# A change to a kernel

A Trainium2 kernel in raw Bass. Each change is traced through the code before it is run; then its result is given, and at the end why.

## The inputs

From the reference program:

~~~python
kernel_name = 'mk_xattn_ffn_d2_seqx_r8_44d623'
~~~

The reference program's inputs, by name, type and shape:

~~~text
x: float32 [32, 128, 128]
ctx_1024: float32 [32, 120, 128]
L0_xattn_fm_w: float32 [8, 8]
L0_xattn_fm_b: float32 [8]
L0_xattn_fc_w: float32 [128, 256]
L0_xattn_fc_b: float32 [128]
L0_ffn_w_red: float32 [128, 16]
L0_ffn_wg: float32 [8, 16]
L0_ffn_w1: float32 [8, 128, 512]
L0_ffn_b1: float32 [8, 512]
L0_ffn_w2: float32 [8, 512, 128]
L0_ffn_b2: float32 [8, 128]
L1_xattn_ln_g: float32 [128]
L1_xattn_ln_b: float32 [128]
L1_xattn_cln_g: float32 [128]
L1_xattn_cln_b: float32 [128]
L1_xattn_Wq: float32 [128, 1024]
L1_xattn_Wkv: float32 [128, 128]
L1_xattn_Wo: float32 [1024, 128]
L1_xattn_Wff1: float32 [128, 1024]
L1_xattn_Wff2: float32 [512, 128]
L1_ffn_router_w: float32 [8, 128]
L1_ffn_w1: float32 [8, 128, 512]
L1_ffn_w2: float32 [8, 512, 128]
~~~

## The kernel

This version passes the check below. Parts that the changes do not touch are left out, as marked.

~~~python
from contextlib import ExitStack
import concourse.bass as bass
from concourse import mybir
F32 = mybir.dt.float32
BF16 = mybir.dt.bfloat16
U32 = mybir.dt.uint32
I32 = mybir.dt.int32
ALU = mybir.AluOpType
ACT = mybir.ActivationFunctionType
AX = mybir.AxisListType.X
B = 32
S = 128
D = 128
C = 120
H = 16
E = 8
F = 512
FC = F // 128
G = 4
HD0 = 8
HD1 = 64
EPS = 1e-5
OFF = -200.0
REGION = B * S + 128
DUMMY = E * REGION
# ... lines 26 to 28 left out
K_SIGN = K_SEL1 + (H // 2) * C
K_SCOL = K_SIGN + 512
K_IOTA8 = K_SCOL + 1
K_EOFF = K_IOTA8 + E
K_PART = K_EOFF + E
K_TILE = K_PART + 1
K_N = K_TILE + NT1 + 1
def reached(eng, sem, n):
    if isinstance(n, int) and n <= 0:
        return
    eng.wait_ge(sem, n)
def steps(eng, first, last, end, unroll, body):
    for i in range(-2, first):
        body(i, i % unroll)
    with eng.Fori(first, last + 2 - unroll, unroll) as i:
        for u in range(unroll):
            body(i + u if u else i, (first + u) % unroll)
    for i in range(last + 1, end + 1):
        body(i, i % unroll)
def alone(eng, tick, *waits):
    if all(isinstance(n, int) for _, n in waits):
        for sem, n in waits:
            reached(eng, sem, n)
        return
    for sem, n in waits:
        reached(eng, sem, n)
    eng.sem_inc(tick[eng.engine.name], 1)
def at_step(i, n):
    return isinstance(i, int) and i == n
def inside(i, shift, n=B):
    return not isinstance(i, int) or 0 <= i + shift < n
def build(nc, A):
    ctx = ExitStack()
    with ctx:
        def sb(name, shape, dt=F32):
            return ctx.enter_context(nc.sbuf_tensor(name, shape, dt))
        def sem(name):
            return ctx.enter_context(nc.semaphore(name))
        bank = [ctx.enter_context(nc.psum_tensor(f"bank{n}", [128, 512], F32)) for n in range(8)]
        xs = [nc.dram_tensor(f"sorted{n}", (DUMMY + 128, D), F32, kind="Internal").ap() for n in range(2)]
        ys = [nc.dram_tensor(f"expert_out{n}", (NT * 128, D), F32, kind="Internal").ap()
              for n, NT in enumerate((NT0, NT1))]
        cst = sb("cst", [128, K_N])
        x = sb("x_sb", [S, B, D])
        cx = sb("cx", [C, B, D])
        wz = sb("wz", [D, G, 128])
        wv0 = sb("wv0", [D, 128])
        zbias = sb("zbias", [128, 1])
        vbias = sb("vbias", [128, 128])
        fcw = sb("fcw", [128, 2, D])
        fcb = sb("fcb", [128, D])
        wred = sb("wred", [16, D])
        wg = sb("wg", [E, 16])
        wgn = sb("wgn", [E, 16])
        wgT = sb("wgT", [16, E])
        wsq = sb("wsq", [E, 4])
        halves = sb("halves", [128, 2])
        router = [sb(f"router{n}", [D, E]) for n in range(2)]
        w1 = sb("w1", [D, E, F])
        w2 = sb("w2", [128, E, FC, D])
        b1 = sb("b1", [128, E, F])
        b2 = sb("b2", [128, E, D])
        wq = sb("wq", [D, 1024])
        wk2 = sb("wk2", [D, 2, HD1])
        wv1 = sb("wv1", [D, HD1])
        wo = sb("wo", [128, 8, D])
        wf1 = sb("wf1", [D, 2, F])
        wf2 = sb("wf2", [128, FC, D])
        lnp = sb("lnp", [D, 4])
        identb = sb("identb", [128, 128], BF16)
        trib = sb("trib", [128, 128], BF16)
        oneb = sb("oneb", [128, 128], BF16)
        sel0 = sb("sel0", [128, G, C], BF16)
        sel1 = sb("sel1", [128, 8, C], BF16)
        zero = sb("zero", [128, D])
        ident = cst[:, K_ID:K_ID + 128]
        base = sb("base", [128, E])
        slot = sb("slot", [128, B, 2], U32)
        slotp = sb("slotp", [128, 2, 2], U32)
        gsum = sb("gsum", [128, B])
        gate = sb("gate", [128, 2, B])
        padidx = sb("padidx", [128, E], U32)
        tcnt = sb("tcnt", [128, 6, E])
        tint = sb("tint", [128, E], I32)
        trow = sb("trow", [1, 3, NT1])
        etab = sb("etab", [1, NT1 + 8], I32)
        rtab = sb("rtab", [1, NT1 + 8], I32)
        slotf = sb("slotf", [128, B, 2])
        slott = sb("slott", [128, 2, B, 2])
        mv = sb("mv", [128, 2, 2])
        mvc = sb("mvc", [128, 2, 2])
        st6 = sb("st6", [128, 3, 6])
        rst = sb("rst", [128, 2, 4])
        rstt = sb("rstt", [128, 4])
        mv1 = sb("mv1", [128, 2, 2])
        xn = sb("xn", [128, 2, D])
        cn = sb("cn", [C, 2, D])
        xcT = sb("xcT", [128, 2, 256])
        qf = sb("qf", [128, 2, 1024])
        kf = sb("kf", [128, 2, G * C])
        qb = sb("qb", [128, 2, 1024], BF16)
        kb = sb("kb", [128, 2, G * C], BF16)
        vz = sb("vz", [128, 128])
        v0 = sb("v0", [C, 2, H, 17])
        v1 = sb("v1", [C, 2, HD1 + 1])
        xpb = sb("xpb", [128, 2, D])
        mx = sb("mx", [128, 128], BF16)
        mT = sb("mT", [128, 128], BF16)
        PT = sb("PT", [C, 4, 512])
        rec = sb("rec", [128, H])
        on = sb("on", [128, 1024])
        oT = sb("oT", [128, 1024])
        sg = sb("sg", [128, 3, F])
        xr = sb("xr", [128, 2, D])
        xrT = sb("xrT", [128, 128])
        lgs = sb("lgs", [128, 8])
        top = sb("top", [128, 8])
        topi = sb("topi", [128, 8], U32)
        topf = sb("topf", [128, 2])
        hot = sb("hot", [128, 3, E], BF16)
        pos = sb("pos", [128, E])
        junk = sb("junk", [128, 8])
        junk2 = sb("junk2", [128, 8])
        slf = sb("slf", [128, 2])
        negm = sb("negm", [128, 1])
        yg = sb("yg", [128, 2, 2, D])
        xt = sb("xt", [128, 4, D])
        xtT = sb("xtT", [128, 2, 128])
        hb = sb("hb", [128, 2, F])
        hg = sb("hg", [128, 2, F])
        hT = sb("hT", [128, 2, F])
        yo = sb("yo", [128, 2, D])
        ld_cst, ld_x0, ld_x, ld_w0, ld_moe0 = (sem(n) for n in ("ld_cst", "ld_x0", "ld_x", "ld_w0", "ld_moe0"))
        ld_w1, ld_moe1 = sem("ld_w1"), sem("ld_moe1")
        made = sem("made")
        tick = {"DVE": sem("tick_vector"), "Pool": sem("tick_gpsimd")}
        made_p = sem("made_p")
        made_t = sem("made_t")
        with nc.Block() as block:
            @block.sync
            def _(sp):
                sp.dma_start(cst[:], A["cst"]).then_inc(ld_cst, 16)
                sp.dma_start(x[:, 0:2, :], A["x"][:, 0:2, :]).then_inc(ld_x0, 16)
                sp.dma_start(cx[:, 0:2, :], A["cx"][:, 0:2, :]).then_inc(ld_x0, 16)
                sp.dma_start(x[:, 2:B, :], A["x"][:, 2:B, :]).then_inc(ld_x, 16)
                sp.dma_start(cx[:, 2:B, :], A["cx"][:, 2:B, :]).then_inc(ld_x, 16)
                sp.dma_start(w1[:], A["w1_0"]).then_inc(ld_moe0, 16)
                sp.dma_start(w2[:], A["w2_0"]).then_inc(ld_moe0, 16)
                sp.dma_start(b1[:], A["b1"].partition_broadcast(128)).then_inc(ld_moe0, 16)
                sp.dma_start(b2[:], A["b2"].partition_broadcast(128)).then_inc(ld_moe0, 16)
            @block.scalar
            def _(act):
                for dst, src in ((wz[:], A["wz"]), (zbias[:], A["zb"]), (vbias[:], A["vb"].partition_broadcast(128)),
                                 (fcw[:], A["fcw"]), (fcb[:], A["fcb"].partition_broadcast(128)),
                                 (wred[:], A["wred"]), (wg[:], A["wg"])):
                    act.dma_start(dst, src).then_inc(ld_w0, 16)
                for dst, src in ((wq[:], A["wq"]), (wk2[:, 0, :], A["wk"]), (wk2[:, 1, :], A["wk"]), (wv1[:], A["wv"]),
                                 (wo[:], A["wo"]), (wf1[:], A["wf1"]), (wf2[:], A["wf2"]), (lnp[:], A["lnp"]),
                                 (router[1][:], A["router"])):
                    act.dma_start(dst, src).then_inc(ld_w1, 16)
            @block.vector
            def _(v):
                v.memset(zero[:], 0.0).then_inc(made, 1)
                v.memset(mx[:], 0.0).then_inc(made, 1)
                v.memset(halves[:, 0:1], -0.5).then_inc(made, 1)
                v.memset(halves[:, 1:2], 0.5).then_inc(made, 1)
                v.memset(v0[:, :, :, 16:17], 1.0).then_inc(made, 1)
                v.memset(v1[:, :, HD1:HD1 + 1], 1.0).then_inc(made, 1)
                v.wait_ge(ld_cst, 16)
                v.tensor_copy(identb[:], ident).then_inc(made, 1)
                v.tensor_copy(trib[:], cst[:, K_TRI:K_TRI + 128]).then_inc(made, 1)
                v.tensor_copy(oneb[:], cst[:, K_ONE:K_ONE + 128]).then_inc(made, 1)
                v.tensor_copy(sel0[:].rearrange("p a b -> p (a b)"), cst[:, K_SEL0:K_SEL0 + G * C]).then_inc(made, 1)
                v.tensor_copy(sel1[:].rearrange("p a b -> p (a b)"), cst[:, K_SEL1:K_SEL1 + 8 * C]).then_inc(made, 1)
                v.tensor_copy(base[:], cst[:, K_EOFF:K_EOFF + E]).then_inc(made, 1)
                v.wait_ge(ld_w0, 112)
                v.tensor_tensor(wz[:].rearrange("p g c -> p (g c)"), wz[:].rearrange("p g c -> p (g c)"),
                                cst[:, K_SIGN:K_SIGN + 512], ALU.mult).then_inc(made, 1)
                v.tensor_tensor(zbias[:], zbias[:], cst[:, K_SCOL:K_SCOL + 1], ALU.mult).then_inc(made, 1)
                v.wait_ge(made, 14)
                v.tensor_copy(wv0[:].rearrange("p (g j e) -> p g j e", g=G, j=4),
                              wz[:].rearrange("p g (j e) -> p g j e", j=4)[:, :, :, 0:HD0]).then_inc(made, 1)
                v.tensor_tensor_reduce(wgn[:], wg[:], wg[:], 1.0, 0.0, ALU.mult, ALU.add,
                                       wsq[:, 0:1]).then_inc(made, 1)
                v.wait_ge(made_p, 1)
                v.tensor_scalar(wsq[:, 2:3], wsq[:, 1:2], 1e-4, None, ALU.max).then_inc(made, 1)
                v.wait_ge(made, 17)
                v.reciprocal(wsq[:, 3:4], wsq[:, 2:3]).then_inc(made, 1)
                v.wait_ge(made, 18)
                v.tensor_scalar(wgn[:], wg[:], wsq[:, 3:4], None, ALU.mult).then_inc(made, 1)
                v.wait_ge(made_t, 1)
                v.tensor_copy(wgT[:], bank[0][0:16, 0:E]).then_inc(made, 1)
                v.wait_ge(made_t, 2)
                v.tensor_copy(router[0][:], bank[1][:, 0:E]).then_inc(made, 1)
            @block.gpsimd
            def _(pool):
                pool.wait_ge(made, 16)
                pool.tensor_tensor(wsq[:, 1:2], wsq[:, 0:1], halves[0:E, 1:2], ALU.pow).then_inc(made_p, 1)
            @block.tensor
            def _(pe):
                pe.wait_ge(made, 19)
                pe.transpose(bank[0][0:16, 0:E], wgn[:], ident[0:E, 0:E]).then_inc(made_t, 1)
                pe.wait_ge(made, 20)
                pe.matmul(bank[1][:, 0:E], wred[:], wgT[:], start=True, stop=True).then_inc(made_t, 1)
        def route(layer, v, p, b, sems, part):
            logits, ranks, totals = sems["logits"], sems["ranks"], sems["totals"]
            chain = sems["chain"]
            K = sems["K"]
            c0 = b * K
            def after(n):
                reached(v, chain, c0 + n)
            if part == 0:
                v.tensor_copy(lgs[:], logits).then_inc(chain, 1)
                alone(v, tick, (chain, c0 + 1))
                v.max(top[:], lgs[:]).then_inc(chain, 1)
                alone(v, tick, (chain, c0 + 2))
                v.max_index(topi[:], top[:], lgs[:]).then_inc(chain, 1)
                if layer == 0:
                    v.tensor_scalar(negm[:], top[:, 0:1], -1.0, None, ALU.mult).then_inc(chain, 1)
                else:
                    v.tensor_tensor(gsum[:, bass.ds(b, 1)], top[:, 1:2], top[:, 0:1],
                                    ALU.subtract).then_inc(chain, 1)
# ... lines 251 to 253 left out
                v.tensor_scalar(hot[:, 0, :], cst[:, K_IOTA8:K_IOTA8 + E], topf[:, 0:1], None,
                                ALU.is_equal).then_inc(chain, 1)
                if layer == 1:
                    v.tensor_scalar(hot[:, 1, :], cst[:, K_IOTA8:K_IOTA8 + E], topf[:, 1:2], None,
                                    ALU.is_equal).then_inc(chain, 1)
                    after(7)
                    v.tensor_tensor(hot[:, 2, :], hot[:, 0, :], hot[:, 1, :], ALU.add).then_inc(chain, 1)
            else:
                n = 6 if layer == 0 else 8
                v.tensor_tensor(pos[:], ranks, base[:], ALU.add).then_inc(chain, 1)
                after(n + 1)
                v.tensor_tensor_reduce(junk2[:], pos[:], hot[:, 0, :], 1.0, 0.0, ALU.mult, ALU.add,
                                       slf[:, 0:1]).then_inc(chain, 1)
                if layer == 1:
                    v.tensor_tensor_reduce(junk[:], pos[:], hot[:, 1, :], 1.0, 0.0, ALU.mult, ALU.add,
                                           slf[:, 1:2]).then_inc(chain, 1)
                v.tensor_tensor(base[:], base[:], totals, ALU.add).then_inc(chain, 1)
                n += 3 + layer
                after(n)
                reached(v, sems["kept"], b - 1)
                v.tensor_copy(slotp[:, p, 0:1 + layer], slf[:, 0:1 + layer]).then_inc(chain, 1)
        (x_stat, x_rstd, x_norm, tf_done, tf_out, zq_done, zk_done, zv_done, q_exp, k_exp, vz_done, v_exp,
         qk_cast, xpb_done) = (sem("a_" + n) for n in (
# ... lines 277 to 287 left out
        ROUTE0 = dict(logits=bank[6][:, 128:128 + E], ranks=bank[6][:, 256:256 + E],
                      totals=bank[6][:, 384:384 + E], chain=chain, kept=kept0, K=10)
        with nc.Block() as block:
            @block.tensor
            def _(pe):
                def body(i, p):
# ... lines 294 to 331 left out
                    def st(j):
                        for g in range(G):
                            o = bank[j][0:C, 128 * g:128 * g + 128]
                            pe.matmul(o, kf[32 * j:32 * j + 16, p, C * g:C * g + C],
                                      qf[32 * j:32 * j + 16, p, 128 * g:128 * g + 128], start=True, stop=False)
                            mm = pe.matmul(o, sel0[32 * j:32 * j + 32, g, :], mT[32 * j:32 * j + 32, :],
                                           start=False, stop=True)
                        mm.then_inc(st_done, 1)
                    def pv(j):
                        pe.wait_ge(p_exp, 4 * i + j + 1)
                        for g in range(G):
                            h = 4 * g + j
                            mm = pe.matmul(bank[7][:, 17 * h:17 * h + 17], PT[:, j, 128 * g:128 * g + 128],
                                           v0[:, p, h, :], start=True, stop=True)
                        mm.then_inc(pv_done, 1)
# ... lines 347 to 376 left out
                mtp = bank[5][:, 0:64].bitcast(BF16)
                steps(pe, 3, 28, B, 2, body)
            @block.scalar
            def _(act):
                def body(i, p):
                    q = 1 - p
                    if inside(i, 1):
                        act.wait_ge(tf_done, i + 2)
                        act.activation(xcT[:, q, 0:128 + C], bank[4][:, 0:128 + C], ACT.Copy).then_inc(tf_out, 1)
                        act.wait_ge(zq_done, i + 2)
                        act.activation(qf[:, q, 0:512], bank[6][:, :], ACT.Exp, bias=zbias[:]).then_inc(q_exp, 1)
                        act.wait_ge(zk_done, i + 2)
                        act.activation(kf[:, q, :], bank[5][:, 0:G * C], ACT.Exp, bias=zbias[:]).then_inc(k_exp, 1)
                        act.wait_ge(vz_done, i + 2)
                        zv = vz[0:C, :].rearrange("p (h e) -> p h e", e=HD0)
                        act.activation(v0[:, q, :, 0:HD0], zv, ACT.Exp).then_inc(v_exp, 1)
                        act.activation(v0[:, q, :, HD0:16], zv, ACT.Exp, scale=-1.0).then_inc(v_exp, 1)
                    if inside(i, 0):
                        for j in range(4):
                            act.wait_ge(st_done, 4 * i + j + 1)
                            reached(act, pv_done, 4 * i + j - 3)
                            act.activation(PT[:, j, :], bank[j][0:C, :], ACT.Exp,
                                           scale=float(D) ** -0.5).then_inc(p_exp, 1)
                            if j == 0 and inside(i, -1):
                                act.wait_ge(tr_done, i)
                                act.activation(xrT[:], bank[6][:, 0:128], ACT.Copy).then_inc(tr_out, 1)
                    elif inside(i, -1):
                        act.wait_ge(tr_done, i)
                        act.activation(xrT[:], bank[6][:, 0:128], ACT.Copy).then_inc(tr_out, 1)
                    if inside(i, -1):
                        act.wait_ge(chain, 10 * (i - 1) + 4)
                        act.activation(junk[:], lgs[:], ACT.Exp, bias=negm[:],
                                       accum_out=gsum[:, bass.ds(i - 1, 1)]).then_inc(gexp, 1)
                    if inside(i, 0):
                        act.wait_ge(ot_done, i + 1)
                        act.activation(oT[:, 0:256], bank[5][:, 0:256], ACT.Copy).then_inc(ot_out, 1)
                steps(act, 3, 28, B, 2, body)
            @block.vector
            def _(v):
                def body(i, p):
# ... lines 417 to 435 left out
                    if inside(i, 2):
                        if at_step(i, -2):
                            v.wait_ge(ld_x0, 32)
                            v.wait_ge(made, 21)
                        elif at_step(i, 0):
                            v.wait_ge(ld_x, 32)
                        v.bn_stats(st6[:, 0, :], x[:, bass.ds(i + 2, 1), :].rearrange("p b d -> p (b d)")).then_inc(x_stat, 1)
# ... lines 443 to 472 left out
                def norm_r(i, q):
                    v.wait_ge(xr_rstd, 2 * i)
                    if inside(i, -3):
                        v.wait_ge(scat[q], 8 * (i - 1 - q))
                    v.tensor_scalar(xr[:, q, :], x[:, bass.ds(i - 1, 1), :].rearrange("p b d -> p (b d)"),
                                    mv1[:, q, 0:1], rst[:, q, 1:2], ALU.subtract, ALU.mult).then_inc(xr_norm, 1)
                steps(v, 3, 28, B, 2, body)
            @block.gpsimd
            def _(pool):
                def body(i, p):
                    q = 1 - p
                    if inside(i, 1):
                        alone(pool, tick, (q_exp, i + 2))
                        pool.tensor_copy(qb[:, q, 0:512], qf[:, q, 0:512]).then_inc(qk_cast, 1)
                        alone(pool, tick, (k_exp, i + 2))
                        pool.tensor_copy(kb[:, q, :], kf[:, q, :]).then_inc(qk_cast, 1)
                        reached(pool, x1_done, i)
                        pool.tensor_tensor(xpb[:, q, :], x[:, bass.ds(i + 1, 1), :].rearrange("p b d -> p (b d)"),
                                           fcb[:], ALU.add).then_inc(xpb_done, 1)
                    if inside(i, 2):
                        if at_step(i, -2):
                            pool.wait_ge(ld_x0, 32)
                        elif at_step(i, 0):
                            pool.wait_ge(ld_x, 32)
                        reached(pool, tf_done, i + 1)
                        pool.tensor_copy(cn[:, p, :], cx[:, bass.ds(i + 2, 1), :].rearrange(
                            "p b d -> p (b d)")).then_inc(c_copy, 1)
                        alone(pool, tick, (x_stat, 2 * (i + 2) + 2), (x_norm, i + 1))
                        pool.tensor_scalar(rstt[:, 0:1], mv[:, p, 1:2], EPS, None, ALU.add).then_inc(x_rstd, 1)
                        pool.wait_ge(x_rstd, 2 * (i + 2) + 1)
                        pool.tensor_tensor(rst[:, p, 0:1], rstt[:, 0:1], halves[:, 0:1], ALU.pow).then_inc(x_rstd, 1)
                    if inside(i, -1):
                        alone(pool, tick, (chain, 10 * i))
                        pool.tensor_copy(slot[:, bass.ds(i - 1, 1), 0:1].rearrange("p a b -> p (a b)"),
                                         slotp[:, q, 0:1]).then_inc(kept0, 1)
                        pool.indirect_dma_start(xs[0], bass.IndirectOffsetOnAxis(ap=slotp[:, q, 0:1], axis=0),
                                                xr[:, q, :], None).then_inc(scat[q], 16)
                    if inside(i, 0):
                        alone(pool, tick, (xr_stat, 2 * i + 2))
                        pool.tensor_scalar(rstt[:, 1:2], mv1[:, p, 1:2], EPS, None, ALU.add).then_inc(xr_rstd, 1)
                        pool.wait_ge(xr_rstd, 2 * i + 1)
                        pool.tensor_tensor(rst[:, p, 1:2], rstt[:, 1:2], halves[:, 0:1], ALU.pow).then_inc(xr_rstd, 1)
                steps(pool, 3, 28, B, 2, body)
        def table_and_pads(layer, NT, tag):
            tab, pads = sem(tag + "tab"), sem(tag + "pads")
            gt = sem(tag + "gates")
            ge = sem(tag + "gate_exp")
            with nc.Block() as block:
                @block.vector
                def _(v):
                    count = [0]
                    def step(ins):
                        count[0] += 1
                        ins.then_inc(tab, 1)
                        v.wait_ge(tab, count[0])
                    n, tl, cum, dd = (tcnt[:, k, :] for k in range(4))
                    step(v.tensor_scalar(pos[:], base[:], cst[:, K_PART:K_PART + 1], None, ALU.add))
                    step(v.tensor_copy(padidx[:], pos[:]))
                    v.memset(junk[:], 1.0).then_inc(gt, 1)
                    step(v.tensor_tensor(n, base[:], cst[:, K_EOFF:K_EOFF + E], ALU.subtract))
                    step(v.tensor_scalar(n, n, 127.0, None, ALU.add))
                    step(v.tensor_copy(tint[:], n))
                    step(v.tensor_scalar(tint[:], tint[:], 7, None, ALU.arith_shift_right))
                    step(v.tensor_copy(tl, tint[:]))
                    v.wait_ge(gt, 1)
                    step(v.tensor_tensor_scan(cum, junk[:], tl, 0.0, ALU.mult, ALU.add))
                    step(v.tensor_scalar(dd, tl, -128.0, float(REGION), ALU.mult, ALU.add))
                    t = cst[0:1, K_TILE:K_TILE + NT]
                    ex, row, s1 = (trow[:, k, 0:NT] for k in range(3))
                    step(v.memset(ex, 0.0))
                    step(v.tensor_scalar(row, t, 128.0, None, ALU.mult))
                    for e in range(E):
                        step(v.scalar_tensor_tensor(out=ex, in0=t, scalar=cum[0:1, e:e + 1], in1=ex,
                                                    op0=ALU.is_ge, op1=ALU.add))
                        step(v.tensor_scalar(s1, t, cum[0:1, e:e + 1], dd[0:1, e:e + 1], ALU.is_ge, ALU.mult))
                        step(v.tensor_tensor(row, row, s1, ALU.add))
                    step(v.tensor_scalar(s1, ex, float(E - 1), None, ALU.min))
                    step(v.tensor_copy(etab[:, 0:NT], s1))
                    step(v.tensor_scalar(s1, row, float(DUMMY), None, ALU.min))
                    step(v.tensor_copy(rtab[:, 0:NT], s1))
                    dl, diff = tcnt[:, 4, :], tcnt[:, 5, :]
                    step(v.tensor_tensor(dl, cum, tl, ALU.subtract))
                    step(v.scalar_tensor_tensor(out=dl, in0=dl, scalar=128.0, in1=cst[:, K_EOFF:K_EOFF + E],
                                                op0=ALU.mult, op1=ALU.subtract))
                    step(v.tensor_tensor(diff[:, 1:E], dl[:, 1:E], dl[:, 0:E - 1], ALU.subtract))
                    part = slice(0, 1 + layer)
                    step(v.tensor_copy(slotf[:, :, part], slot[:, :, part]))
                    step(v.tensor_copy(slott[:, 1, :, part], slotf[:, :, part]))
                    for e in range(1, E):
                        step(v.tensor_scalar(slott[:, 0, :, part], slotf[:, :, part], float(e * REGION),
                                             diff[:, e:e + 1], ALU.is_ge, ALU.mult))
                        step(v.tensor_tensor(slott[:, 1, :, part], slott[:, 1, :, part], slott[:, 0, :, part], ALU.add))
                    step(v.tensor_copy(slot[:, :, part], slott[:, 1, :, part]))
                    step(v.tensor_copy(base[:], cst[:, K_EOFF:K_EOFF + E]))
                    if layer == 0:
                        step(v.reciprocal(gate[:, 0, :], gsum[:]))
                    else:
                        v.wait_ge(ge, 1)
                        step(v.tensor_scalar(gsum[:], gate[:, 1, :], 1.0, None, ALU.add))
                        step(v.reciprocal(gate[:, 0, :], gsum[:]))
                        step(v.tensor_tensor(gate[:, 1, :], gate[:, 1, :], gate[:, 0, :], ALU.mult))
                if layer == 1:
                    @block.scalar
                    def _(act):
                        act.activation(gate[:, 1, :], gsum[:], ACT.Exp).then_inc(ge, 1)
                @block.gpsimd
                def _(pool):
                    pool.dma_start(xs[layer][DUMMY:DUMMY + 128, :], zero[:]).then_inc(pads, 16)
                    pool.wait_ge(tab, 2)
                    for e in range(E):
                        pool.indirect_dma_start(xs[layer], bass.IndirectOffsetOnAxis(ap=padidx[:, e:e + 1], axis=0),
                                                zero[:], None).then_inc(pads, 16)
                    pool.wait_ge(pads, 16 * (E + 1))
                    if layer == 0:
                        for q in range(2):
                            pool.wait_ge(scat[q], 8 * B)
                    else:
                        for q in range(2):
                            pool.wait_ge(scat2[q], 16 * B)
        table_and_pads(0, NT0, "t0_")
        def experts(layer, NT, tag):
            last = NT - 3
            x_in = [sem(f"{tag}x_in{k}") for k in range(4)]
            y_out = [sem(f"{tag}y_out{k}") for k in range(2)]
            (t_done, t_out, h_done, hb_done, g_done, ht_done, ht_out, y_done, y_sb) = (
                sem(tag + n) for n in ("t_done", "t_out", "h_done", "hb_done", "g_done", "ht_done", "ht_out",
                                       "y_done", "y_sb"))
            ld = (ld_moe0, 64) if layer == 0 else (ld_moe1, 32)
            with nc.Block() as block:
                @block.sync
                def _(sp):
                    def body(t, k):
                        if inside(t, 2, NT):
                            k2 = (k + 2) % 4
                            r = sp.value_load(rtab[0:1, bass.ds(t + 2, 1)], min_val=0, max_val=DUMMY)
                            reached(sp, t_done, t - 1)
                            sp.dma_start(xt[:, k2, :], xs[layer][bass.ds(r, 128), :]).then_inc(x_in[k2], 16)
                        if inside(t, -1, NT):
                            k1 = (k - 1) % 2
                            sp.wait_ge(y_sb, t)
                            sp.dma_start(ys[layer][bass.ds((t - 1) * 128, 128), :], yo[:, k1, :]).then_inc(y_out[k1], 16)
                    steps(sp, 5, last, NT, 4, body)
                    for k in range(2):
                        sp.wait_ge(y_out[k], 16 * len(range(k, NT, 2)))
                @block.tensor
                def _(pe):
                    def body(t, k):
                        p = k % 2
                        if inside(t, 2, NT):
                            k2 = (k + 2) % 4
                            pe.wait_ge(x_in[k2], 4 * (t + 2 - k2) + 16)
                            reached(pe, t_out, t + 1)
                            pe.transpose(bank[6 + p][:, 0:128], xt[:, k2, :], ident).then_inc(t_done, 1)
                        if inside(t, 1, NT):
                            if at_step(t, -1):
                                pe.wait_ge(*ld)
                            e = pe.value_load(etab[0:1, bass.ds(t + 1, 1)], min_val=0, max_val=E - 1)
                            reached(pe, (hb_done if layer == 0 else g_done), t)
                            pe.wait_ge(t_out, t + 2)
                            pe.matmul(bank[1 - p][:, :], xtT[:, 1 - p, :],
                                      w1[:].rearrange("p e f -> p (e f)")[:, bass.ds(e * F, F)],
                                      start=True, stop=True).then_inc(h_done, 1)
                        if inside(t, -1, NT):
                            e = pe.value_load(etab[0:1, bass.ds(t - 1, 1)], min_val=0, max_val=E - 1)
                            pe.wait_ge(ht_out, t)
                            reached(pe, y_sb, t - 2)
                            for c in range(FC):
                                mm = pe.matmul(bank[5 - p][:, 0:D], hT[:, 1 - p, 128 * c:128 * c + 128],
                                               w2[:].rearrange("p e c d -> p (e c d)")[:, bass.ds(e * F + c * D, D)],
                                               start=(c == 0), stop=(c == FC - 1))
                            mm.then_inc(y_done, 1)
                        if inside(t, 0, NT):
                            pe.wait_ge(g_done, t + 1)
                            reached(pe, ht_out, t - 1)
                            for c in range(FC):
                                mm = pe.transpose(bank[2 + p][:, 128 * c:128 * c + 128],
                                                  hg[:, p, 128 * c:128 * c + 128], ident)
                            mm.then_inc(ht_done, 1)
                    steps(pe, 5, last, NT, 4, body)
                @block.scalar
                def _(act):
                    def body(t, k):
                        p = k % 2
                        if inside(t, 2, NT):
                            act.wait_ge(t_done, t + 3)
                            reached(act, h_done, t + 1)
                            act.activation(xtT[:, p, :], bank[6 + p][:, 0:128], ACT.Copy).then_inc(t_out, 1)
                        if inside(t, 1, NT):
                            reached(act, ht_done, t)
                            if layer == 0:
                                act.wait_ge(hb_done, t + 2)
                                act.activation(hg[:, 1 - p, :], hb[:, 1 - p, :], ACT.Gelu).then_inc(g_done, 1)
                            else:
                                act.wait_ge(h_done, t + 2)
                                act.activation(hg[:, 1 - p, :], bank[1 - p][:, :], ACT.Gelu).then_inc(g_done, 1)
                    steps(act, 5, last, NT, 4, body)
                @block.vector
                def _(v):
                    def body(t, k):
                        p = k % 2
                        if inside(t, 1, NT) and layer == 0:
                            if at_step(t, -1):
                                v.wait_ge(ld_moe0, 64)
                            e = v.value_load(etab[0:1, bass.ds(t + 1, 1)], min_val=0, max_val=E - 1)
                            reached(v, g_done, t)
                            v.wait_ge(h_done, t + 2)
                            v.tensor_tensor(hb[:, 1 - p, :], bank[1 - p][:, :],
                                            b1[:].rearrange("p e f -> p (e f)")[:, bass.ds(e * F, F)],
                                            ALU.add).then_inc(hb_done, 1)
                        if inside(t, -1, NT):
                            if layer == 0:
                                e = v.value_load(etab[0:1, bass.ds(t - 1, 1)], min_val=0, max_val=E - 1)
                            v.wait_ge(y_done, t)
                            if inside(t, -3, NT):
                                v.wait_ge(y_out[1 - p], 8 * (t - 1 - (1 - p)))
                            if layer == 0:
                                v.tensor_tensor(yo[:, 1 - p, :], bank[5 - p][:, 0:D],
                                                b2[:].rearrange("p e d -> p (e d)")[:, bass.ds(e * D, D)],
                                                ALU.add).then_inc(y_sb, 1)
                            else:
                                v.tensor_copy(yo[:, 1 - p, :], bank[5 - p][:, 0:D]).then_inc(y_sb, 1)
                        if inside(t, 0, NT):
                            v.wait_ge(ht_done, t + 1)
                            reached(v, y_done, t - 1)
                            v.tensor_copy(hT[:, p, :], bank[2 + p][:, :]).then_inc(ht_out, 1)
                    steps(v, 5, last, NT, 4, body)
        experts(0, NT0, "e0_")
        scat2 = [sem(f"b_scat{p}") for p in range(2)]
        gidx = sb("gidx", [128, 2, 2], U32)
        gi_done, gi2_done = sem("gi_done"), sem("gi2_done")
        gath = [sem(f"b_gath{p}") for p in range(2)]
        (x2_done, x_stat, c_stat, x_rstd, x_norm, c_norm, tf_done, tf_out, q_done, q_out, kv_done, kv_out,
         qk_cast) = (sem("b_" + n) for n in (
             "x2_done", "x_stat", "c_stat", "x_rstd", "x_norm", "c_norm", "tf_done", "tf_out", "q_done", "q_out",
             "kv_done", "kv_out", "qk_cast"))
        q_out_v = sem("b_q_out_v")
        (sm_done, max_done, mt_done, mt_out, st_done, p_exp, pv_done, rec_done, on_done, ot_done, ot_out,
         ff_done, g_exp, s_step, x3_done, acc_done) = (sem("b_" + n) for n in (
             "sm_done", "max_done", "mt_done", "mt_out", "st_done", "p_exp", "pv_done", "rec_done", "on_done",
             "ot_done", "ot_out", "ff_done", "g_exp", "s_step", "x3_done", "acc_done"))
        ot_out_v = sem("b_ot_out_v")
        (xr_stat, xr_rstd, xr_norm, tr_done, tr_out, lg_done, rk_done, chain) = (sem("b_" + n) for n in (
            "xr_stat", "xr_rstd", "xr_norm", "tr_done", "tr_out", "lg_done", "rk_done", "chain"))
        K1 = 13
        kept1 = sem("b_kept")
        ROUTE1 = dict(logits=bank[7][:, 128:128 + E], ranks=bank[7][:, 256:256 + E],
                      totals=bank[7][:, 384:384 + E], chain=chain, kept=kept1, K=K1)
        with nc.Block() as block:
            @block.sync
            def _(sp):
                sp.dma_start(w1[:], A["w1_1"]).then_inc(ld_moe1, 16)
                sp.dma_start(w2[:], A["w2_1"]).then_inc(ld_moe1, 16)
            @block.tensor
            def _(pe):
                mtp = bank[7][:, 0:64].bitcast(BF16)
                def body(i, p):
                    q = 1 - p
                    if inside(i, 0):
                        pe.wait_ge(qk_cast, 3 * i + 3)
                        for k in range(4):
                            r, c0 = 64 * (k // 2), 4 * (k % 2)
                            if k == 0:
                                reached(pe, x3_done, i)
                            else:
                                reached(pe, on_done, 4 * i - 4 + k + 1)
                            for c in range(4):
                                mm = pe.matmul(bank[k][:, C * c:C * c + C],
                                               qb[r:r + 64, p, 128 * (c0 + c):128 * (c0 + c) + 128],
                                               kb[r:r + 64, p, 0:C], start=True, stop=True)
                            mm.then_inc(sm_done, 1)
                    if inside(i, 1):
                        pe.wait_ge(x_norm, i + 2)
                        pe.wait_ge(c_norm, i + 2)
                        reached(pe, ot_out, i)
                        pe.transpose(bank[7][:, 0:128], xn[:, q, :], ident)
                        pe.transpose(bank[7][:, 128:128 + C], cn[:, q, :], ident[0:C, 0:C]).then_inc(tf_done, 1)
                        pe.wait_ge(tf_out, 2 * i + 4)
                        reached(pe, s_step, 4 * i)
                        for k in range(2):
                            for c in range(4):
                                mm = pe.matmul(bank[4 + k][:, 128 * c:128 * c + 128],
                                               wq[:, 128 * (4 * k + c):128 * (4 * k + c) + 128], xcT[:, q, 0:128],
                                               start=True, stop=True)
                            mm.then_inc(q_done, 1)
                        reached(pe, ot_out_v, i)
                        pe.matmul(bank[6][:, 0:C], wk2[:].rearrange("p a b -> p (a b)"), xcT[:, q, 128:128 + C],
                                  start=True, stop=True)
                        pe.matmul(bank[6][0:C, 128:128 + HD1], xcT[:, q, 128:128 + C], wv1[:], start=True,
                                  stop=True).then_inc(kv_done, 1)
                    if inside(i, 0):
                        pe.wait_ge(max_done, 4 * i + 4)
                        pe.transpose(mtp, mx[:], identb[:]).then_inc(mt_done, 1)
                    if inside(i, -1):
                        pe.wait_ge(xr_norm, i)
                        if inside(i, 0):
                            pe.wait_ge(mt_out, i + 1)
                        pe.transpose(bank[7][:, 0:128], xr[:, q, :], ident).then_inc(tr_done, 1)
                    def st(k):
                        r, c0 = 64 * (k // 2), 4 * (k % 2)
                        for c in range(4):
                            o = bank[k][0:C, 128 * c:128 * c + 128]
                            pe.matmul(o, kf[r:r + 64, p, 0:C],
                                      qf[r:r + 64, p, 128 * (c0 + c):128 * (c0 + c) + 128], start=True, stop=False)
                            mm = pe.matmul(o, sel1[r:r + 64, c0 + c, :], mT[r:r + 64, :], start=False, stop=True)
                        mm.then_inc(st_done, 1)
                    def pv(k):
                        pe.wait_ge(p_exp, 4 * i + k + 1)
                        for c in range(4):
                            mm = pe.matmul(bank[k][:, 65 * c:65 * c + 65], PT[:, k, 128 * c:128 * c + 128],
                                           v1[:, p, :], start=True, stop=True)
                        mm.then_inc(pv_done, 1)
# ... lines 784 to 832 left out
                pe.wait_ge(ld_w1, 144)
                steps(pe, 3, 28, B, 2, body)
            @block.scalar
            def _(act):
                def evac_r(i):
                    act.wait_ge(tr_done, i)
                    act.activation(xrT[:], bank[7][:, 0:128], ACT.Copy).then_inc(tr_out, 1)
                def body(i, p):
                    q = 1 - p
                    if inside(i, 1):
                        act.wait_ge(tf_done, i + 2)
                        act.activation(xcT[:, q, 0:128], bank[7][:, 0:128], ACT.Identity, bias=lnp[:, 1:2],
                                       scale=lnp[:, 0:1]).then_inc(tf_out, 1)
                        act.activation(xcT[:, q, 128:128 + C], bank[7][:, 128:128 + C], ACT.Identity,
                                       bias=lnp[:, 3:4], scale=lnp[:, 2:3]).then_inc(tf_out, 1)
                        act.wait_ge(q_done, 2 * i + 3)
                        act.activation(qf[:, q, 0:512], bank[4][:, :], ACT.Copy).then_inc(q_out, 1)
                        act.wait_ge(kv_done, i + 2)
                        act.activation(kf[:, q, 0:C], bank[6][:, 0:C], ACT.Copy).then_inc(kv_out, 1)
                        act.activation(v1[:, q, 0:HD1], bank[6][0:C, 128:128 + HD1], ACT.Copy).then_inc(kv_out, 1)
                    if inside(i, 0):
                        for k in range(4):
                            act.wait_ge(st_done, 4 * i + k + 1)
                            act.activation(PT[:, k, :], bank[k][0:C, :], ACT.Exp,
                                           scale=float(HD1) ** -0.5).then_inc(p_exp, 1)
                            if k == 0 and inside(i, -1):
                                evac_r(i)
                        act.wait_ge(ff_done, 2 * i + 1)
                        act.activation(sg[:, 0, :], bank[4][:, :], ACT.Exp, scale=-1.0).then_inc(g_exp, 1)
                        act.wait_ge(ot_done, 2 * i + 2)
                        act.activation(oT[:, 0:512], bank[7][:, :], ACT.Copy).then_inc(ot_out, 1)
                    elif inside(i, -1):
                        evac_r(i)
                if True:
                    act.wait_ge(ld_w1, 144)
                steps(act, 3, 28, B, 2, body)
            @block.vector
            def _(v):
                def norm_r(i, q):
                    v.wait_ge(xr_rstd, 2 * i)
                    if inside(i, -3):
                        v.wait_ge(scat2[q], 16 * (i - 1 - q))
                    v.tensor_scalar(xr[:, q, :], x[:, bass.ds(i - 1, 1), :].rearrange("p b d -> p (b d)"),
                                    mv1[:, q, 0:1], rst[:, q, 1:2], ALU.subtract, ALU.mult).then_inc(xr_norm, 1)
                def body(i, p):
# ... lines 878 to 918 left out
                    def norm_o(k):
                        r, c0 = k // 2, 4 * (k % 2)
                        o = bank[k][:, 0:4 * 65].rearrange("p (c e) -> p c e", e=65)
                        rk = rec[:, 4 * k:4 * k + 4].rearrange("p (c e) -> p c e", e=1)
                        v.wait_ge(pv_done, 4 * i + k + 1)
                        v.reciprocal(rk, o[:, :, 64:65]).then_inc(rec_done, 1)
                        v.wait_ge(rec_done, 4 * i + k + 1)
                        if k == 0:
                            reached(v, ot_done, 2 * i)
                        dst = on[:].rearrange("p (c r e) -> p c r e", c=8, r=2)[:, c0:c0 + 4, r, :]
                        v.tensor_tensor(dst, o[:, :, 0:64], rk.broadcast_to([128, 4, 64]),
                                        ALU.mult).then_inc(on_done, 1)
# ... lines 931 to 937 left out
                    if inside(i, 0):
# ... lines 939 to 957 left out
                        v.bn_aggr(mv1[:, p, :], st6[:, 1, :]).then_inc(xr_stat, 1)
                steps(v, 3, 28, B, 2, body)
            @block.gpsimd
            def _(pool):
                def gather(b, p):
                    pool.tensor_copy(gidx[:, p, 0:1], slot[:, bass.ds(b, 1), 0:1].rearrange(
                        "p a b -> p (a b)")).then_inc(gi_done, 1)
                    alone(pool, tick, (gi_done, b + 1))
                    pool.indirect_dma_start(yg[:, p, 0, :], None, ys[0], bass.IndirectOffsetOnAxis(
                        ap=gidx[:, p, 0:1], axis=0)).then_inc(gath[p], 16)
                def body(i, p):
                    q = 1 - p
                    if at_step(i, -2):
                        gather(0, 0)
                        gather(1, 1)
                    if inside(i, 1):
                        alone(pool, tick, (kv_out, 2 * i + 3))
                        pool.tensor_copy(kb[:, q, 0:C], kf[:, q, 0:C]).then_inc(qk_cast, 1)
                        alone(pool, tick, (q_out, i + 2))
                        pool.tensor_copy(qb[:, q, 0:512], qf[:, q, 0:512]).then_inc(qk_cast, 1)
                        alone(pool, tick, (q_out_v, i + 2))
                        pool.tensor_copy(qb[:, q, 512:1024], qf[:, q, 512:1024]).then_inc(qk_cast, 1)
                    if inside(i, 2):
                        alone(pool, tick, (x_stat, 2 * (i + 2) + 2), (c_stat, 2 * (i + 2) + 2))
                        pool.tensor_scalar(rstt[:, 0:1], mv[:, p, 1:2], 1.0 + EPS, EPS * EPS, ALU.mult,
                                           ALU.add).then_inc(x_rstd, 1)
                        pool.tensor_scalar(rstt[0:C, 2:3], mvc[0:C, p, 1:2], EPS, None, ALU.add).then_inc(x_rstd, 1)
                        pool.wait_ge(x_rstd, 4 * (i + 2) + 2)
                        pool.tensor_tensor(rst[:, p, 0:1], rstt[:, 0:1], halves[:, 0:1], ALU.pow).then_inc(x_rstd, 1)
                        pool.tensor_tensor(rst[0:C, p, 2:3], rstt[0:C, 2:3], halves[0:C, 0:1],
                                           ALU.pow).then_inc(x_rstd, 1)
                    if inside(i, 4):
                        pool.wait_ge(x2_done, i + 3)
                        gather(i + 4, p)
                    if inside(i, -1):
                        alone(pool, tick, (chain, K1 * i))
                        pool.tensor_copy(slot[:, bass.ds(i - 1, 1), :].rearrange("p a b -> p (a b)"),
                                         slotp[:, q, :]).then_inc(kept1, 1)
                        for n in range(2):
                            pool.indirect_dma_start(xs[1], bass.IndirectOffsetOnAxis(ap=slotp[:, q, n:n + 1], axis=0),
                                                    xr[:, q, :], None).then_inc(scat2[q], 16)
                    if inside(i, 0):
                        alone(pool, tick, (xr_stat, 2 * i + 2))
                        pool.tensor_scalar(rstt[:, 1:2], mv1[:, p, 1:2], EPS, None, ALU.add).then_inc(xr_rstd, 1)
                        pool.wait_ge(xr_rstd, 2 * i + 1)
                        pool.tensor_tensor(rst[:, p, 1:2], rstt[:, 1:2], halves[:, 0:1], ALU.pow).then_inc(xr_rstd, 1)
                steps(pool, 3, 26, B, 2, body)
        table_and_pads(1, NT1, "t1_")
        experts(1, NT1, "e1_")
        gath2 = [sem(f"c_gath{p}") for p in range(2)]
        o_step, o_store = sem("o_step"), sem("o_store")
        with nc.Block() as block:
            @block.gpsimd
            def _(pool):
                def body(b, p):
                    alone(pool, tick, (o_step, 2 * b - 2))
                    pool.tensor_copy(gidx[:, p, :], slot[:, bass.ds(b, 1), :].rearrange(
                        "p a b -> p (a b)")).then_inc(gi2_done, 1)
                    alone(pool, tick, (gi2_done, b + 1))
                    for n in range(2):
                        pool.indirect_dma_start(yg[:, p, n, :], None, ys[1], bass.IndirectOffsetOnAxis(
                            ap=gidx[:, p, n:n + 1], axis=0)).then_inc(gath2[p], 16)
                body(0, 0)
                body(1, 1)
                with pool.Fori(2, B - 1, 2) as b:
                    body(b, 0)
                    body(b + 1, 1)
            @block.vector
            def _(v):
                with v.Fori(0, B - 1, 2) as b0:
                    for p in range(2):
                        b = b0 + p if p else b0
                        xi = x[:, bass.ds(b, 1), :].rearrange("p b d -> p (b d)")
                        v.wait_ge(gath2[p], 16 * b0 + 32)
                        v.scalar_tensor_tensor(out=xi, in0=yg[:, p, 0, :], scalar=gate[:, 0, bass.ds(b, 1)], in1=xi,
                                               op0=ALU.mult, op1=ALU.add).then_inc(o_step, 1)
                        v.wait_ge(o_step, 2 * b + 1)
                        v.scalar_tensor_tensor(out=xi, in0=yg[:, p, 1, :], scalar=gate[:, 1, bass.ds(b, 1)], in1=xi,
                                               op0=ALU.mult, op1=ALU.add).then_inc(o_step, 1)
            @block.sync
            def _(sp):
                for n in range(8):
                    sp.wait_ge(o_step, 8 * n + 8)
                    sp.dma_start(A["out"][:, 4 * n:4 * n + 4, :], x[:, 4 * n:4 * n + 4, :]).then_inc(o_store, 16)
                sp.wait_ge(o_store, 128)
def shape_constants(np):
    k = np.zeros((128, K_N), np.float32)
# ... lines 1045 to 1059 left out
def kernel(x, ctx_1024, L0_xattn_fm_w, L0_xattn_fm_b, L0_xattn_fc_w, L0_xattn_fc_b, L0_ffn_w_red, L0_ffn_wg,
# ... lines 1061 to 1088 left out
    A = {k[3:]: nc.dram_tensor(k, a.shape, mybir.dt.from_np(a.dtype), kind="ExternalInput").ap()
         for k, a in arrays.items()}
    A["out"] = nc.dram_tensor("out_x", (S, B, D), F32, kind="ExternalOutput").ap()
# ... lines 1092 to 1095 left out
~~~

## The check

Each version is built for the chip and then run in the instruction-level simulator with its race detector on. The run must end, and the outputs must be finite and agree with the reference within bounds. A version can fail by a data race, a semaphore race, a deadlock, NaN or inf, wrong values, a read of memory that it has not written, or a refusal by the build. The simulator fills memory that was never written with NaN and refuses most reads of bytes that still belong to an earlier tile.

## Change 1, to the kernel above

~~~diff
--- before.py
+++ after.py
@@ -157,7 +157,7 @@
         hb = sb("hb", [128, 2, F])
         hg = sb("hg", [128, 2, F])
         hT = sb("hT", [128, 2, F])
-        yo = sb("yo", [128, 2, D])
+        yo = sb("yo", [128, 4, D])
         ld_cst, ld_x0, ld_x, ld_w0, ld_moe0 = (sem(n) for n in ("ld_cst", "ld_x0", "ld_x", "ld_w0", "ld_moe0"))
         ld_w1, ld_moe1 = sem("ld_w1"), sem("ld_moe1")
         made = sem("made")
@@ -593,7 +593,7 @@
         def experts(layer, NT, tag):
             last = NT - 3
             x_in = [sem(f"{tag}x_in{k}") for k in range(4)]
-            y_out = [sem(f"{tag}y_out{k}") for k in range(2)]
+            y_out = [sem(f"{tag}y_out{k}") for k in range(4)]
             (t_done, t_out, h_done, hb_done, g_done, ht_done, ht_out, y_done, y_sb) = (
                 sem(tag + n) for n in ("t_done", "t_out", "h_done", "hb_done", "g_done", "ht_done", "ht_out",
                                        "y_done", "y_sb"))
@@ -601,19 +601,28 @@
             with nc.Block() as block:
                 @block.sync
                 def _(sp):
+                    def load(t, k):
+                        r = sp.value_load(rtab[0:1, bass.ds(t, 1)], min_val=0, max_val=DUMMY)
+                        reached(sp, t_done, t - 3)
+                        sp.dma_start(xt[:, k, :], xs[layer][bass.ds(r, 128), :]).then_inc(x_in[k], 16)
                     def body(t, k):
-                        if inside(t, 2, NT):
-                            k2 = (k + 2) % 4
-                            r = sp.value_load(rtab[0:1, bass.ds(t + 2, 1)], min_val=0, max_val=DUMMY)
-                            reached(sp, t_done, t - 1)
-                            sp.dma_start(xt[:, k2, :], xs[layer][bass.ds(r, 128), :]).then_inc(x_in[k2], 16)
+                        if at_step(t, -2):
+                            load(0, 0)
+                            load(1, 1)
+                        if inside(t, 4, NT):
+                            load(t + 4, k)
+                    steps(sp, 5, last - 4, NT, 4, body)
+                @block.gpsimd
+                def _(pool):
+                    def body(t, k):
                         if inside(t, -1, NT):
-                            k1 = (k - 1) % 2
-                            sp.wait_ge(y_sb, t)
-                            sp.dma_start(ys[layer][bass.ds((t - 1) * 128, 128), :], yo[:, k1, :]).then_inc(y_out[k1], 16)
-                    steps(sp, 5, last, NT, 4, body)
-                    for k in range(2):
-                        sp.wait_ge(y_out[k], 16 * len(range(k, NT, 2)))
+                            k1 = (k - 1) % 4
+                            pool.wait_ge(y_sb, t)
+                            pool.dma_start(ys[layer][bass.ds((t - 1) * 128, 128), :],
+                                           yo[:, k1, :]).then_inc(y_out[k1], 16)
+                    steps(pool, 5, last, NT, 4, body)
+                    for k in range(4):
+                        pool.wait_ge(y_out[k], 16 * len(range(k, NT, 4)))
                 @block.tensor
                 def _(pe):
                     def body(t, k):
@@ -683,14 +692,15 @@
                             if layer == 0:
                                 e = v.value_load(etab[0:1, bass.ds(t - 1, 1)], min_val=0, max_val=E - 1)
                             v.wait_ge(y_done, t)
-                            if inside(t, -3, NT):
-                                v.wait_ge(y_out[1 - p], 8 * (t - 1 - (1 - p)))
+                            k1 = (k - 1) % 4
+                            if inside(t, -5, NT):
+                                v.wait_ge(y_out[k1], 4 * (t - 1 - k1))
                             if layer == 0:
-                                v.tensor_tensor(yo[:, 1 - p, :], bank[5 - p][:, 0:D],
+                                v.tensor_tensor(yo[:, k1, :], bank[5 - p][:, 0:D],
                                                 b2[:].rearrange("p e d -> p (e d)")[:, bass.ds(e * D, D)],
                                                 ALU.add).then_inc(y_sb, 1)
                             else:
-                                v.tensor_copy(yo[:, 1 - p, :], bank[5 - p][:, 0:D]).then_inc(y_sb, 1)
+                                v.tensor_copy(yo[:, k1, :], bank[5 - p][:, 0:D]).then_inc(y_sb, 1)
                         if inside(t, 0, NT):
                             v.wait_ge(ht_done, t + 1)
                             reached(v, y_done, t - 1)
~~~

### Trace

1. The diff by hunk.
 - `yo` goes from `[128, 2, D]` to `[128, 4, D]`.
 - `y_out` goes from two to four semaphores per `experts` call.
 - On SP, a helper `load(t, k)` fetches tile `t` into `xt[:, k, :]`. The body loads tiles 0 and 1 at step -2, then tile `t + 4`, and the steps use `last - 4`.
 - The stores of `yo` to `ys[layer]` move to Pool with `k1 = (k - 1) % 4`, and so do the closing waits on `y_out`.
 - On DVE, `yo` is written at slot `k1`, and the reuse wait becomes `y_out[k1] >= 4 * (t - 1 - k1)` under `inside(t, -5, NT)`.

2. Space. `yo` grows by 2 * 128 * 4 = 1024 bytes per partition. The printed buffers come to roughly 195 KB with about 9.7 KB for `cst`, whose exact width is partly left out. The Trainium skill's page on SBUF gives about 208 KiB usable, 212,992 bytes. Some 18 KB remain, so the growth fits. Semaphores grow by two per call, four in all; the printed names and a generous allowance for the omitted ones stay below the 256 on the core, of which some are reserved.

3. Does SP load every tile exactly once? NT0 and NT1 are in left-out lines, but the passing loop `Fori(5, last + 2 - 4, 4)` followed by `last + 1` tiles exactly only if NT - 7 is a multiple of 4. Shortening `last` by 4 keeps that remainder. Taking NT = 39 as an example: `last` is 36, SP receives 32, and its loop runs `Fori(5, 30, 4)`, with starts 5, 9, ..., 29, covering steps 5 to 32.
 - Step -2 loads 0, 1 and then 2 with k = -2 % 4 = 2.
 - Step -1 loads 3 in slot 3; step 0 loads 4 in slot 0; step 4 loads 8 in slot 0.
 - Step 5 (k = 1) loads 9 in slot 1; step 32 (k = 0) loads 36 in slot 0.
 - Steps 33 and 34 load 37 and 38; step 35 would load 39 and `inside(35, 4, 39)` is false.
 Tiles 0 to 38 are each fetched once, at slot tile % 4. The largest `rtab` index is NT - 1, and `rtab[:, 0:NT]` was filled in the previous block.

4. Can a load overwrite a slot still being read? Tile n replaces tile n - 4. The transpose of tile n - 4 brings `t_done` to n - 3, and `reached(sp, t_done, t - 3)` with t = n asks exactly that. Tile 4 waits for 1, tile 9 for 6. Tiles 0 to 3 wait for nothing, and the previous layer's transposes are finished behind its block. In the old code the argument was t - 1 for tile t + 2, which is the same value.

5. The PE wait `x_in[k2] >= 4 * (t + 2 - k2) + 16` for tile n is 4 * (n - k2) + 16: tile 0 needs 16, tile 4 needs 32, tile 9 (slot 1) needs 48, its third load. The counts match. Could increments of two loads mix on one `x_in`? Tile n + 4 is issued after the transpose of n, which itself waited for the full count, so only one load is in flight per semaphore.

6. Pool's stores. At step t, tile t - 1 goes out after `pool.wait_ge(y_sb, t)`; DVE increments `y_sb` once per tile, in order, on the producing instruction. Step 1 (k = 1) stores tile 0 from slot 0; step 4 (k = 0) stores tile 3 from slot 3; step 5 stores tile 4 from slot 0; step 39 (k = 3) stores tile 38 from slot 2. DVE uses the same formula from the same k. The slots agree on both sides.

7. DVE's reuse wait. For integer t up to 4, `inside(t, -5, NT)` is false, and tiles 0 to 3 find fresh slots. In the loop `inside` returns True for any non-integer; the first trip has t = 5, tile 4, k1 = 0, threshold 4 * 4 = 16, met by the store of tile 0. t = 8 has tile 7, k1 = 3, threshold 16, met by tile 3. Tile 8 on slot 0 needs 32, met by tiles 0 and 4. For the tail, tile 38 on slot 2 needs 4 * 36 = 144, that is nine stores: 2, 6, ..., 34. Correct.

8. Is 16 per store right when the queue changes to Pool? The Trainium skill's page on DMA says a software-generated DMA has all 16 engines post the increment whatever the shape, and only the full 16 means the data landed. A threshold in whole multiples of 16 could still be met by mixed partial increments if two stores shared a semaphore in flight. Store n + 4 requires DVE to write tile n + 4, and that write waits for the full count of store n, so they never overlap. Different slots have different semaphores.

9. The legality of the Pool store. Source is SBUF fp32, destination is DRAM fp32: no cast, no transpose, no PSUM access. The row offset `(t - 1) * 128` is a register expression, at most (NT - 1) * 128, inside `ys`. Pool has no other work in this block, so no Pool neighbour produces its operands. The port lock against DVE can delay descriptor generation but not block it for ever.

10. Deadlock. DVE waits at tile n for store n - 4; Pool reaches that store after `y_sb >= n - 3`, already given. Previously a load on SP stood ahead of a store on one queue; now SP waits only on `t_done`, and Pool only on `y_sb`. PE's `reached(pe, y_sb, t - 2)` guards the unchanged two PSUM banks. The chain always points to earlier tiles.

11. The removed SP closing waits. Pool now waits `16 * len(range(k, NT, 4))`: for NT = 39 slots 0, 1, 2 need 160 and slot 3 needs 144, which are exactly the stores issued. The gathers from `ys[0]` and `ys[1]` run on Pool in later blocks, so they are issued after these waits. All loads are consumed by PE waits, leaving no SP transfer unobserved. SP has more `value_load` sites (about 15 per call), fewer than PE's roughly 22 in the same block.

12. Weighing. No line yields a wrong slot, count or order. The riskiest new access is DVE's rewrite of `yo[:, k1, :]` while Pool's store may still read it; `v.wait_ge(y_out[k1], 4 * (t - 1 - k1))` closes it, and the final Pool waits close the later gathers. The forecast is that this version passes.

Verdict before the run: it passes the check (chance of passing: 91 in 100).

### Result

The version passed the check.

## Why change 1 passed

A near version deadlocked:

~~~text
DeadlockException: Deadlock detected!
simulate(): machine quiescent with 5 timeline(s) still parked — deadlock:
  The program has branches, so an instruction said to be still to come may never run.
  Core 0: PE is stuck at I-3295 (EventSemaphore, just before kernel.py:634): e0_x_in1 (Sem157) is 144 and must be >= 160. Everything found on this core that adds to it has run; SP I-2530 (DMACopy, kernel.py:607) is the last in program order.
[cut]
~~~

From that version to this one:

~~~diff
--- before.py
+++ after.py
@@ -592,5 +592,5 @@
         table_and_pads(0, NT0, "t0_")
         def experts(layer, NT, tag):
-            last = NT - 5
+            last = NT - 3
             x_in = [sem(f"{tag}x_in{k}") for k in range(4)]
             y_out = [sem(f"{tag}y_out{k}") for k in range(4)]
@@ -612,5 +612,5 @@
                         if inside(t, 4, NT):
                             load(t + 4, k)
-                    steps(sp, 5, last, NT, 4, body)
+                    steps(sp, 5, last - 4, NT, 4, body)
                 @block.gpsimd
                 def _(pool):
~~~

The place most easily broken is the loop split in `steps`. The rule comes from the code: `Fori(first, last + 2 - unroll, unroll)` runs whole groups of four and Python resumes at `last + 1`, so `last - first + 1` must be a multiple of 4. With `last = NT - 3`, that is NT - 7; `steps(sp, 5, last - 4, NT, 4, body)` keeps the remainder. For NT = 39, SP loops over steps 5 to 32 and the tail at 33 and 34 loads tiles 37 and 38. The shortening also keeps loads in range, because `inside` is true for every register step; with last 36, step 36 would load tile 40 (not run).

The near version had `last = NT - 5` for every engine and `steps(sp, 5, last, NT, 4, body)`. For 39 the loop again covers 5 to 32, but the tail starts at 35, skipping steps 33 and 34. SP never loads tiles 37 and 38. PE at step 35 waits for tile 37 in slot 1: 4 * 36 + 16 = 160. Nine loads, tiles 1 to 33, give 144. This matches the message on `e0_x_in1`; NT0 = 39 is therefore likely, though its line is not printed.

Slot reuse is closed by `reached(sp, t_done, t - 3)` and by `v.wait_ge(y_out[k1], 4 * (t - 1 - k1))`.

On a chip. No chip run of this version is shown, and a pass in the simulator leaves that open.

The trace in hindsight. Step 3 decided it: it stated the multiple-of-four condition and ran the head, loop and tail of SP.

One false statement, step 10: "Pool only on `y_sb`". Pool also runs `pool.wait_ge(y_out[k], 16 * len(range(k, NT, 4)))` at its end, as step 11 says; those counts, 160, 160, 160 and 144, match the stores, so the conclusion stands.

Step 3's NT = 39 was an example, since NT0 and NT1 are left out; the near message makes it likely for NT0 and says nothing of NT1. Step 2 rested on the partly unprinted `K_N`; the accepted build settles space. The pass also settles slots, counts and deadlock in the simulator.

To carry over. When one engine's prefetch distance changes in a loop with peeled ends and unrolling, check that the shifted last step keeps the trip count a multiple of the unroll, and that the tail covers every remaining tile the consumer waits for.
